# Regrouping of the final combine: fourteen whole pairs and four single batches, with part of the adds moved behind the expert tiles

A Trainium2 kernel in raw Bass, reviewed for correctness before it was run.

## The reference

~~~python
import numpy as np
import jax
import jax.numpy as jnp
def _softmax(x, axis=-1):
    return jax.nn.softmax(x, axis=axis)
def _gelu(x):
    return jax.nn.gelu(x, approximate=True)
def _silu(x):
    return jax.nn.silu(x)
def _sigmoid(x):
    return jax.nn.sigmoid(x)
def _layernorm(x, axis=-1, eps=1e-05):
    m = jnp.mean(x, axis=axis, keepdims=True)
    v = jnp.var(x, axis=axis, keepdims=True)
    return (x - m) / jnp.sqrt(v + eps)
def _scatter_add(tgt, idx, src, axis=0):
    return tgt.at[idx].add(src)
def _segment_sum(src, seg, n):
    return jax.ops.segment_sum(src, seg, n)
kernel_name = 'mk_flamingo_gated_d2_seqx_r4_776502'
def setup_inputs(seed: int=0):
    np.random.seed(seed)
    _w = jnp.asarray
    def _rec_inputs():
        import jax
        import jax.numpy as jnp
        _rk = jax.random.key(seed)
        x = -0.000125 + 0.9999 * jax.random.normal(jax.random.fold_in(_rk, 1), (32, 128, 256), jnp.float32)
        _lenS = 128 - jax.random.randint(jax.random.fold_in(_rk, 7), (32,), 0, max(1, 128 // 4) + 1, jnp.int32)
        _lenS2 = 128 - jax.random.randint(jax.random.fold_in(_rk, 8), (32,), 0, max(1, 128 // 4) + 1, jnp.int32)
        _ctx_1024P = jax.random.normal(jax.random.fold_in(_rk, 11), (32, 16, 256), jnp.float32)
        _ctx_1024c = jax.random.dirichlet(jax.random.fold_in(_rk, 511), 0.3 * jnp.ones((16,), jnp.float32), (32, 128))
        _ctx_1024t = jnp.einsum('bsk,bkd->bsd', _ctx_1024c, _ctx_1024P)
        _ctx_1024t = _ctx_1024t * jax.lax.rsqrt(jnp.mean(jnp.square(_ctx_1024t)) + 1e-12) * 0.953939
        ctx_1024 = -1.52775e-05 + 0.999936 * (_ctx_1024t + 0.3 * jax.random.normal(jax.random.fold_in(_rk, 611), (32, 128, 256), jnp.float32))
        _validS = jnp.arange(128)[None, :] < _lenS[:, None]
        _validS2 = jnp.arange(128)[None, :] < _lenS2[:, None]
        _causal = jnp.tril(jnp.ones((128, 128), dtype=bool))
        mask_BxS2_ik0 = jnp.where(jnp.broadcast_to(_validS2[:, :], (32, 128)), 0, 1).astype(jnp.int32)
        _g = jax.random.normal(jax.random.fold_in(_rk, 9001), (2, 2), jnp.float32)
        _g = jnp.sign(_g) * jnp.maximum(jnp.abs(_g), 1.0) + (_g == 0) * 1.0
        g_xattn = _g[0]
        g_ffn = _g[1]
        return (x, ctx_1024, mask_BxS2_ik0, g_xattn, g_ffn)
    x, ctx_1024, mask_BxS2_ik0, g_xattn, g_ffn = _rec_inputs()
    def _L0_xattn_setup():
        import jax, jax.numpy as jnp
        import numpy as np
        DECAY = 0.9
        key = jax.random.key(seed)
        k1, k2, k3 = jax.random.split(key, 3)
        B, S, D = (8, 1024, 256)
        q = jax.random.normal(k1, (B, S, D), dtype=jnp.float32)
        k = jax.random.normal(k2, (B, S, D), dtype=jnp.float32)
        v = jax.random.normal(k3, (B, S, D), dtype=jnp.float32)
        return {'q': q, 'k': k, 'v': v}
    _L0_xattn_all = _L0_xattn_setup()
    _L0_xattn_in = {k: v for k, v in _L0_xattn_all.items() if k in ()}
    del _L0_xattn_all
    def _L0_ffn_setup():
        import jax, jax.numpy as jnp
        import numpy as np
        B, C, D, O = (4, 1024, 256, 256)
        PROJ = 64
        RANKS = [1, 2, 4, 8]
        E = len(RANKS)
        CLAMP_MAX = float(np.log(1.0 / 0.01))
        def _l2norm(v, axis):
            return v / jnp.maximum(jnp.linalg.norm(v, axis=axis, keepdims=True), 1e-12)
        key = jax.random.key(seed)
        ks = jax.random.split(key, 16)
        inp = {'x': jax.random.normal(ks[0], (B, C, D), dtype=jnp.float32), 'W': jax.random.normal(ks[1], (O, D), dtype=jnp.float32) / np.sqrt(D), 'Wp': jax.random.normal(ks[2], (PROJ, D), dtype=jnp.float32) / np.sqrt(D), 'bp': jnp.zeros((PROJ,), dtype=jnp.float32), 'sim': jax.random.normal(ks[3], (PROJ, E), dtype=jnp.float32) * 0.01, 'temp': jnp.full((1,), np.log(1.0 / 0.5), dtype=jnp.float32)}
        for i, r in enumerate(RANKS):
            inp[f'Wd{i}'] = jax.random.normal(ks[4 + 2 * i], (r, D), dtype=jnp.float32) / r
            inp[f'Wu{i}'] = jax.random.normal(ks[5 + 2 * i], (O, r), dtype=jnp.float32) * 0.01
        return inp
    _L0_ffn_all = _L0_ffn_setup()
    _L0_ffn_in = {k: v for k, v in _L0_ffn_all.items() if k in ('W', 'Wp', 'bp', 'sim', 'temp', 'Wd0', 'Wu0', 'Wd1', 'Wu1', 'Wd2', 'Wu2', 'Wd3', 'Wu3')}
    del _L0_ffn_all
    def _L1_xattn_setup():
        import jax, jax.numpy as jnp
        import numpy as np
        BSZ, QLEN, KLEN = (2, 256, 512)
        QD = KD = VD = HID = 256
        NH = 16
        HD = HID // NH
        SCALE = 1.0 / HD ** 0.5
        NEG_INF = -1e+30
        key = jax.random.key(seed)
        ks = jax.random.split(key, 8)
        query = jax.random.normal(ks[0], (BSZ, QLEN, QD), dtype=jnp.float32)
        k_in = jax.random.normal(ks[1], (BSZ, KLEN, KD), dtype=jnp.float32)
        v_in = jax.random.normal(ks[2], (BSZ, KLEN, VD), dtype=jnp.float32)
        attn_mask = jax.random.randint(ks[3], (BSZ, KLEN), 0, 2, dtype=jnp.int32)
        def xavier(k, fan_in, fan_out):
            lim = (6.0 / (fan_in + fan_out)) ** 0.5
            return jax.random.uniform(k, (fan_in, fan_out), jnp.float32, -lim, lim)
        Wq = xavier(ks[4], QD, HID)
        Wk = xavier(ks[5], KD, HID)
        Wv = xavier(ks[6], VD, HID)
        Wo = xavier(ks[7], HID, QD)
        return {'query': query, 'key': k_in, 'value': v_in, 'attn_mask': attn_mask, 'Wq': Wq, 'Wk': Wk, 'Wv': Wv, 'Wo': Wo}
    _L1_xattn_all = _L1_xattn_setup()
    _L1_xattn_in = {k: v for k, v in _L1_xattn_all.items() if k in ('Wq', 'Wk', 'Wv', 'Wo')}
    del _L1_xattn_all
    def _L1_ffn_setup():
        import jax, jax.numpy as jnp
        import numpy as np
        D, H, E, K = (256, 256, 8, 2)
        def _moe(x, router_w, w_in, b_in, w_out, b_out):
            B, S, Dm = x.shape
            T = B * S
            x2 = x.reshape(T, Dm)
            logits = x2 @ router_w
            probs = jax.nn.softmax(logits, axis=-1)
            top_p, top_e = jax.lax.top_k(probs, K)
            flat_e = top_e.reshape(-1)
            flat_p = top_p.reshape(-1)
            tok = jnp.repeat(jnp.arange(T), K)
            order = jnp.argsort(flat_e)
            se, sp, st = (flat_e[order], flat_p[order], tok[order])
            xd = x2[st]
            N = xd.shape[0]
            h = jnp.zeros((N, H), x.dtype)
            for e in range(E):
                m = (se == e)[:, None]
                h = h + jnp.where(m, jax.nn.gelu(xd @ w_in[e] + b_in[e]), 0.0)
            y = jnp.zeros((N, Dm), x.dtype)
            for e in range(E):
                m = (se == e)[:, None]
                y = y + jnp.where(m, h @ w_out[e] + b_out[e], 0.0)
            y = y * sp[:, None]
            out = jnp.zeros((T, Dm), x.dtype).at[st].add(y)
            return out.reshape(B, S, Dm)
        key = jax.random.key(seed)
        ks = jax.random.split(key, 5)
        s = lambda k, shape, scale: jax.random.normal(k, shape, dtype=jnp.float32) * scale
        return {'input_batch': s(ks[0], (2, 128, D), 1.0), 'router_w': s(ks[1], (D, E), D ** (-0.5)), 'w_in': s(ks[2], (E, D, H), D ** (-0.5)), 'b_in': jnp.zeros((E, H), jnp.float32), 'w_out': s(ks[3], (E, H, D), H ** (-0.5)), 'b_out': jnp.zeros((E, D), jnp.float32)}
    _L1_ffn_all = _L1_ffn_setup()
    _L1_ffn_in = {k: v for k, v in _L1_ffn_all.items() if k in ('router_w', 'w_in', 'b_in', 'w_out', 'b_out')}
    del _L1_ffn_all
    return {'x': x, 'ctx_1024': ctx_1024, 'mask_BxS2_ik0': mask_BxS2_ik0, 'g_xattn': g_xattn, 'g_ffn': g_ffn, 'L0_ffn_W': _L0_ffn_in['W'], 'L0_ffn_Wp': _L0_ffn_in['Wp'], 'L0_ffn_bp': _L0_ffn_in['bp'], 'L0_ffn_sim': _L0_ffn_in['sim'], 'L0_ffn_temp': _L0_ffn_in['temp'], 'L0_ffn_Wd0': _L0_ffn_in['Wd0'], 'L0_ffn_Wu0': _L0_ffn_in['Wu0'], 'L0_ffn_Wd1': _L0_ffn_in['Wd1'], 'L0_ffn_Wu1': _L0_ffn_in['Wu1'], 'L0_ffn_Wd2': _L0_ffn_in['Wd2'], 'L0_ffn_Wu2': _L0_ffn_in['Wu2'], 'L0_ffn_Wd3': _L0_ffn_in['Wd3'], 'L0_ffn_Wu3': _L0_ffn_in['Wu3'], 'L1_xattn_Wq': _L1_xattn_in['Wq'], 'L1_xattn_Wk': _L1_xattn_in['Wk'], 'L1_xattn_Wv': _L1_xattn_in['Wv'], 'L1_xattn_Wo': _L1_xattn_in['Wo'], 'L1_ffn_router_w': _L1_ffn_in['router_w'], 'L1_ffn_w_in': _L1_ffn_in['w_in'], 'L1_ffn_b_in': _L1_ffn_in['b_in'], 'L1_ffn_w_out': _L1_ffn_in['w_out'], 'L1_ffn_b_out': _L1_ffn_in['b_out']}
def reference(x, ctx_1024, mask_BxS2_ik0, g_xattn, g_ffn, L0_ffn_W, L0_ffn_Wp, L0_ffn_bp, L0_ffn_sim, L0_ffn_temp, L0_ffn_Wd0, L0_ffn_Wu0, L0_ffn_Wd1, L0_ffn_Wu1, L0_ffn_Wd2, L0_ffn_Wu2, L0_ffn_Wd3, L0_ffn_Wu3, L1_xattn_Wq, L1_xattn_Wk, L1_xattn_Wv, L1_xattn_Wo, L1_ffn_router_w, L1_ffn_w_in, L1_ffn_b_in, L1_ffn_w_out, L1_ffn_b_out):
    import jax
    import jax.numpy as jnp
    def _L0_xattn_ref(q, k, v):
        import jax, jax.numpy as jnp
        import numpy as np
        DECAY = 0.9
        kv = jnp.swapaxes(k * v, 0, 1)
        def step(r, kv_t):
            r = DECAY * r + kv_t
            return (r, r)
        r0 = jnp.zeros(q.shape[:1] + q.shape[2:], dtype=q.dtype)
        _, rs = jax.lax.scan(step, r0, kv)
        return q * jnp.swapaxes(rs, 0, 1)
    def _L0_ffn_ref(x, W, Wp, bp, sim, temp, Wd0, Wu0, Wd1, Wu1, Wd2, Wu2, Wd3, Wu3):
        import jax, jax.numpy as jnp
        import numpy as np
        B, C, D, O = (4, 1024, 256, 256)
        PROJ = 64
        RANKS = [1, 2, 4, 8]
        E = len(RANKS)
        CLAMP_MAX = float(np.log(1.0 / 0.01))
        def _l2norm(v, axis):
            return v / jnp.maximum(jnp.linalg.norm(v, axis=axis, keepdims=True), 1e-12)
        base = jnp.einsum('bcd,od->bco', x, W)
        xf = x.reshape(-1, x.shape[-1])
        proj = _l2norm(xf @ Wp.T + bp, axis=1)
        simn = _l2norm(sim, axis=0)
        scale = jnp.exp(jnp.minimum(temp, CLAMP_MAX))
        logits = proj @ simn * scale
        lw = jax.nn.softmax(logits, axis=1)
        top1 = jnp.argmax(lw, axis=1)
        ret = jnp.where(jnp.arange(E)[None, :] == top1[:, None], lw, 0.0)
        ret = ret.reshape(x.shape[0], x.shape[1], E)
        downs = (Wd0, Wd1, Wd2, Wd3)
        ups = (Wu0, Wu1, Wu2, Wu3)
        l = jnp.stack([jnp.einsum('bcr,or->bco', jnp.einsum('bcd,rd->bcr', x, d), u) for d, u in zip(downs, ups)], axis=2)
        res = jnp.sum(ret[..., None] * l, axis=2)
        return base + res
    def _L1_xattn_ref(query, key, value, attn_mask, Wq, Wk, Wv, Wo):
        import jax, jax.numpy as jnp
        import numpy as np
        BSZ, QLEN, KLEN = (2, 256, 512)
        QD = KD = VD = HID = 256
        NH = 16
        HD = HID // NH
        SCALE = 1.0 / HD ** 0.5
        NEG_INF = -1e+30
        bsz, qlen, _ = query.shape
        klen = key.shape[1]
        head_q = (query @ Wq).reshape(bsz, qlen, NH, HD)
        head_k = (key @ Wk).reshape(bsz, klen, NH, HD)
        head_v = (value @ Wv).reshape(bsz, klen, NH, HD)
        attn_score = jnp.einsum('bind,bjnd->bijn', head_q, head_k) * SCALE
        mask = (attn_mask == 0)[:, None, :, None]
        attn_score = jnp.where(mask, NEG_INF, attn_score)
        attn_prob = jax.nn.sigmoid(attn_score)
        attn_vec = jnp.einsum('bijn,bjnd->bind', attn_prob, head_v)
        attn_vec = attn_vec.reshape(bsz, qlen, HID)
        return attn_vec @ Wo
    def _L1_ffn_ref(input_batch, router_w, w_in, b_in, w_out, b_out):
        import jax, jax.numpy as jnp
        import numpy as np
        D, H, E, K = (256, 256, 8, 2)
        def _moe(x, router_w, w_in, b_in, w_out, b_out):
            B, S, Dm = x.shape
            T = B * S
            x2 = x.reshape(T, Dm)
            logits = x2 @ router_w
            probs = jax.nn.softmax(logits, axis=-1)
            top_p, top_e = jax.lax.top_k(probs, K)
            flat_e = top_e.reshape(-1)
            flat_p = top_p.reshape(-1)
            tok = jnp.repeat(jnp.arange(T), K)
            order = jnp.argsort(flat_e)
            se, sp, st = (flat_e[order], flat_p[order], tok[order])
            xd = x2[st]
            N = xd.shape[0]
            h = jnp.zeros((N, H), x.dtype)
            for e in range(E):
                m = (se == e)[:, None]
                h = h + jnp.where(m, jax.nn.gelu(xd @ w_in[e] + b_in[e]), 0.0)
            y = jnp.zeros((N, Dm), x.dtype)
            for e in range(E):
                m = (se == e)[:, None]
                y = y + jnp.where(m, h @ w_out[e] + b_out[e], 0.0)
            y = y * sp[:, None]
            out = jnp.zeros((T, Dm), x.dtype).at[st].add(y)
            return out.reshape(B, S, Dm)
        return _moe(input_batch, router_w, w_in, b_in, w_out, b_out)
    x = x + jnp.tanh(g_xattn[0]) * _L0_xattn_ref(_layernorm(x, axis=-1), ctx_1024, ctx_1024)
    x = x + jnp.tanh(g_ffn[0]) * _L0_ffn_ref(_layernorm(x, axis=-1), L0_ffn_W, L0_ffn_Wp, L0_ffn_bp, L0_ffn_sim, L0_ffn_temp, L0_ffn_Wd0, L0_ffn_Wu0, L0_ffn_Wd1, L0_ffn_Wu1, L0_ffn_Wd2, L0_ffn_Wu2, L0_ffn_Wd3, L0_ffn_Wu3)
    x = x + jnp.tanh(g_xattn[1]) * _L1_xattn_ref(_layernorm(x, axis=-1), ctx_1024, ctx_1024, mask_BxS2_ik0, L1_xattn_Wq, L1_xattn_Wk, L1_xattn_Wv, L1_xattn_Wo)
    x = x + jnp.tanh(g_ffn[1]) * _L1_ffn_ref(_layernorm(x, axis=-1), L1_ffn_router_w, L1_ffn_w_in, L1_ffn_b_in, L1_ffn_w_out, L1_ffn_b_out)
    return x
_drawn_inputs = setup_inputs
def setup_inputs(seed=0):
    import zlib
    import numpy as np
    out = dict(_drawn_inputs(seed))
    spreads = {'g_ffn': (-1.0, 0.6),
     'L0_ffn_bp': (0.0, 0.8),
     'L1_ffn_b_in': (0.0, 0.8),
     'L1_ffn_b_out': (0.0, 0.8)}
    factors = {'L0_ffn_Wp': 8.0,
     'L0_ffn_sim': 8.0,
     'L0_ffn_Wd0': 8.0,
     'L0_ffn_Wu0': 8.0,
     'L0_ffn_Wd1': 8.0,
     'L0_ffn_Wu1': 8.0,
     'L0_ffn_Wd2': 8.0,
     'L0_ffn_Wu2': 8.0,
     'L0_ffn_Wd3': 8.0,
     'L0_ffn_Wu3': 8.0,
     'L1_ffn_router_w': 2.701,
     'L1_ffn_w_in': 2.705}
    for name, (base, spread) in spreads.items():
        noise = np.random.default_rng([zlib.crc32(name.encode()), seed]).standard_normal(out[name].shape)
        drawn = base * np.exp(spread * noise) if base else spread * noise
        out[name] = jnp.asarray(drawn.astype(out[name].dtype))
    for name, factor in factors.items():
        out[name] = (out[name] * factor).astype(out[name].dtype)
    return out
~~~

## The kernel before

This version passed the check below.

Parts that the change does not touch are left out, as marked.

~~~python
import math
from contextlib import ExitStack
import concourse.bass as bass
from concourse import mybir
F32 = mybir.dt.float32
F16 = mybir.dt.float16
U32 = mybir.dt.uint32
I32 = mybir.dt.int32
ALU = mybir.AluOpType
ACT = mybir.ActivationFunctionType
AX = mybir.AxisListType.X
BATCH, S, D = 32, 128, 256
KT = D // 128
NP = BATCH // 2
HEADS, HD = 16, 16
PROJ = 64
RANKS = (1, 2, 4, 8)
NA = len(RANKS)
RSUM = sum(RANKS)
SMALL = PROJ + RSUM + NA
NE = 8
PROBS = 2
TOP = 2
TOKENS = BATCH * S
BLK = 256
SUB = BLK // 128
CAP = TOKENS + BLK
TILES = (TOP * TOKENS + NE * (BLK - 1)) // BLK
BLOCKS = SUB * TILES
SPARES = TILES - TOP * TOKENS // BLK
LEFT = BLOCKS * 128
XB, YB, CHUNK = 5, 5, 8
WIDE = D + 1
LN_EPS = 1e-5
CLAMP_MAX = 4.605170185988092
C_BASE, C_K, C_V, C_Q, C_SMALL = 0, 256, 512, 768, 1024
C_ROUTER = C_SMALL + SMALL
WCOLS = C_ROUTER + NE
K_CAP, K_ID = 0, NE
K_TRI = K_ID + NE
K_THR = K_TRI + NE * NE
K_BLK = K_THR + NE * (TOKENS // 128)
EARLY, EARLY_PAIRS = 16, 12
STAGES = (8, EARLY_PAIRS, 14, NP)
PLANNED = EARLY + -(-(TILES - EARLY) // CHUNK) * CHUNK
KCOLS = K_BLK + PLANNED
# ... lines 47 to 49 left out
def build(nc, x, ctx, mask, gates_in, temp, bp, sim, wall, wp, wu, wo, w_in, b_in, w_out, b_out, decay, eye, before,
          routing, y_rows_in, left_rows_in, out):
    st = ExitStack()
    with st:
        def sb(name, shape, dt=F32):
            return st.enter_context(nc.sbuf_tensor(name, shape, dt))
        def bank(name, dt=F32):
            return st.enter_context(nc.psum_tensor(name, [128, 512], dt))
        def sem(name):
            return st.enter_context(nc.semaphore(name))
# ... lines 60 to 125 left out
        def sb(name, shape, dt=F32):
            return pairs.enter_context(nc.sbuf_tensor(name, shape, dt))
        def two(name, shape, dt=F32):
            return [sb(f"{name}{i}", shape, dt) for i in range(2)]
        def right(name, shape, dt=F32):
            return front.enter_context(nc.sbuf_tensor(name, shape, dt, side="right"))
        def right_two(name, shape, dt=F32):
            return [right(f"{name}{i}", shape, dt) for i in range(2)]
        LN = "ABCE"
# ... lines 135 to 197 left out
        def several(name, n, shape, dt=F32):
            return [st.enter_context(nc.sbuf_tensor(f"{name}{i}", shape, dt, side="right")) for i in range(n)]
        xb = several("xb", XB, [128, SUB, WIDE])
        xb_hi = several("xb_hi", 2, [128, KT, BLK], F16)
        xb_lo = several("xb_lo", 2, [128, KT, BLK], F16)
        h_f32 = several("h_f32", 2, [128, KT, BLK])
        h_hi = several("h_hi", 2, [128, KT, BLK], F16)
        h_lo = several("h_lo", 2, [128, KT, BLK], F16)
        y_out = several("y_out", YB, [128, SUB, D])
        y_row = several("y_row", YB, [128, SUB], U32)
        pairs.close()
        rsig = outer("rsig", [128, BATCH, NE])
# ... lines 210 to 215 left out
        top_exp = outer("top_exp", [128, BATCH, TOP])
        y_got = [outer(f"y_got{i}", [128, 2, TOP * D]) for i in range(PICK_BUFS)]
        result = [outer(f"result{i}", [128, 2, D]) for i in range(PICK_BUFS)]
        names = ["R", "T", "J", "F", "G", "S0", "S1", "O"]
        P = {n: bank(f"ps_{n}") for n in names}
# ... lines 221 to 233 left out
        hid_banks = [P[n][:, :].rearrange("p (k s) -> p k s", k=KT) for n in ("F", "S0")]
        y_banks = [P[n][:, :].rearrange("p (b d) -> p b d", b=SUB) for n in ("J", "S1")]
        s_gates = sem("gates_and_temperature_loaded")
        s_sim = sem("similarities_loaded")
# ... lines 238 to 324 left out
        s_y_out = sem("expert_output_made")
        s_y_kept = [sem(f"expert_output_scattered{i}") for i in range(YB)]
        s_got = [sem(f"outputs_loaded{i}") for i in range(PICK_BUFS)]
        s_half = sem("first_choice_added")
        s_scaled = sem("second_choice_scaled")
        s_sum = sem("choices_summed")
        s_fin = sem("output_made")
        s_out = [sem(f"output_stored{i}") for i in range(PICK_BUFS)]
        N_CONST = 5
        N_IOTA = 2 * NA + 1 + 4
        scratch = [nc.dram_tensor(f"parts_scratch{i}", (len(KINDS), 128, KT * 256), F16, kind="Internal").ap()
                   for i in range(2)]
        store_x = nc.dram_tensor("store_x", (NE * CAP + SPARES * BLK, WIDE), F32, kind="Internal").ap()
        store_y = nc.dram_tensor("store_y", (AGAIN + LEFT, D), F32, kind="Internal").ap()
        block = st.enter_context(nc.Block())
        def side(i):
            return 0 if i <= EARLY else (i - EARLY) % 2
        def used_up_to(i):
            return max((j + 1 for j in range(i) if side(j) == side(i)), default=0)
        def plan_reader(eng, line, top):
            row_at, known = LINES.index(line), {}
# ... lines 346 to 354 left out
            def entry(i, ahead=2):
                for j in (i, i + ahead):
                    if j < PLANNED and j not in known and (j < EARLY or i >= EARLY):
                        load(j // CHUNK * CHUNK)
                return known[i]
            return entry
        @block.sync
        def _(sp):
            def rows(t, p):
                return t[2 * p:2 * p + 2].rearrange("b s d -> s b d")
            def load_x(p):
                q = p % 2
# ... lines 367 to 401 left out
                src = (w_in, w_out)[n % 2]
                need(sp, s_ew_lo, n - 1)
                sp.dma_start(w_stage[n % 2][:, :, :], src[n // 2].rearrange("(k p) c -> p k c", p=128))\
                    .then_inc(s_ew[n % 2], 16)
            row_at = plan_reader(sp, "row", NE * CAP + (SPARES - 1) * BLK)
            def load_block(i):
                n = i % XB
                if i == 0:
                    for k in "kqv":
                        sp.wait_ge(s_part[k], NP)
                    for x in range(2):
                        sp.wait_ge(s_scat[x], 16 * 2 * TOP * EARLY_PAIRS // 2)
                if i == EARLY:
                    for x in range(2):
                        sp.wait_ge(s_scat[x], 16 * 2 * TOP * NP // 2)
                    sp.wait_ge(s_spare, 16 * SPARES)
                if i >= XB:
                    sp.wait_ge(s_xb_t, i - XB + 1)
                    sp.wait_ge(s_y_row, i - XB + 1)
                sp.dma_start(xb[n][:, :, :], store_x[bass.ds(row_at(i, 0), BLK), :]
                             .rearrange("(b p) c -> p b c", b=SUB)).then_inc(s_xb[n], 16)
            def load_outputs(n):
                k = n % PICK_BUFS
                need(sp, s_fin, n + 1 - PICK_BUFS)
                need(sp, s_sum, n + 1 - PICK_BUFS)
                if n == 0 or tiles_of(n) > tiles_of(n - 1):
                    for i in range(YB):
                        sp.wait_ge(s_y_kept[i], 16 * SUB * len(range(i, tiles_of(n), YB)))
                at = LEFT + 2 * n * TOP * 128
                sp.dma_start(y_got[k][:, :, :], store_y[at:at + 2 * TOP * 128]
                             .rearrange("(b s k) d -> s b (k d)", b=2, k=TOP)).then_inc(s_got[k], 16)
            def store_pair(n):
                k = n % PICK_BUFS
                if n < 0:
                    return
                sp.wait_ge(s_fin, n + 1)
                sp.wait_ge(s_sum, n + 1)
                sp.dma_start(out[2 * n:2 * n + 2].rearrange("b s d -> s b d"), result[k][:, :, :]).then_inc(s_out[k], 16)
            zero_rows = zeros[:, :].unsqueeze(1).broadcast_to([128, SUB, WIDE])
            def zero_first(e):
                sp.dma_start(store_x[CAP * e:CAP * e + BLK, :].rearrange("(b p) c -> p b c", b=SUB), zero_rows)\
                    .then_inc(s_pad, 16)
            def zero_spare(i):
                at = NE * CAP + BLK * i
                sp.dma_start(store_x[at:at + BLK, :].rearrange("(b p) c -> p b c", b=SUB), zero_rows)\
                    .then_inc(s_spare, 16)
            walls = wall.rearrange("(k p) c -> p k c", p=128)
            def load_weights(loaded, c, end):
                sp.dma_start(w_f32[:, :, c:end], walls[:, :, c:end]).then_inc(loaded, 16)
            def load_ups():
                sp.wait_ge(s_zero, 1)
                for i in range(3):
                    sp.dma_start(wu_f32[32 * i:32 * i + RSUM, :], wu).then_inc(s_wup, 16)
            def load_constants():
                sp.dma_start(mask_i[:, :], mask).then_inc(s_const, 16)
                sp.dma_start(route[:, :], routing).then_inc(s_const, 16)
                sp.dma_start(before_t[:, :], before).then_inc(s_const, 16)
                sp.dma_start(y_rows[:, :, :], y_rows_in).then_inc(s_const, 16)
                sp.dma_start(left_rows[:, :], left_rows_in).then_inc(s_const, 16)
# ... lines 461 to 588 left out
            load_matrix(15)
            keep_parts("k", 14)
            stack_keys(14)
            keep_parts("q", 14)
            keep_parts("k", 15)
            stack_queries(14)
            stack_keys(15)
            zero_spare(5)
            zero_spare(6)
            load_biases()
            load_block(0)
            load_block(1)
            keep_parts("q", 15)
            load_block(2)
            load_block(3)
            stack_queries(15)
            for i in range(4, TILES):
                load_block(i)
                if i >= READ_AT:
                    load_outputs(i - READ_AT)
                    store_pair(i - READ_AT + 1 - PICK_BUFS)
            for n in range(TILES - READ_AT, NP):
                load_outputs(n)
                store_pair(n + 1 - PICK_BUFS)
            for n in range(NP + 1 - PICK_BUFS, NP):
                store_pair(n)
            for i in range(PICK_BUFS):
                sp.wait_ge(s_out[i], 16 * len(range(i, NP, PICK_BUFS)))
        @block.gpsimd
        def _(pool):
            def small_constants():
                pool.memset(minus_half[:, :], -0.5).then_inc(s_set_p, 1)
                at = 0
                for a, r in enumerate(RANKS):
                    pool.memset(adapter_id[:, :, at:at + r], float(NA - a)).then_inc(s_iota, 1)
                    pool.memset(adapter_wt[:, :, a:a + 1], float(NA - a)).then_inc(s_iota, 1)
                    at += r
                pool.memset(ones16[:, :], 1.0).then_inc(s_iota, 1)
                pool.wait_ge(s_set_p, 1)
            def inverse_root(k, p):
                q = p % 2
                pool.wait_ge(s_var[k], p + 1)
                pool.tensor_tensor(rstd[k][q][:, :], var[k][q][:, :], minus_half[:, 0:2], ALU.pow)\
                    .then_inc(s_rstd[k], 1)
            def inverse_norm(p):
                pool.wait_ge(s_norm, p + 1)
                pool.tensor_tensor(inv_norm[:, :], norm2c[:, :], minus_half[:, 0:2], ALU.pow).then_inc(s_inv, 1)
            def squared(p):
                q = p % 2
# ... lines 638 to 653 left out
            def sum_choices(n):
                k = n % PICK_BUFS
                pool.wait_ge(s_half, 2 * n + 2)
                pool.wait_ge(s_scaled, n + 1)
                pool.tensor_tensor(result[k][:, 1, :], result[k][:, 1, :], y_got[k][:, 1, D:TOP * D], ALU.add)\
                    .then_inc(s_sum, 1)
            def keep_block(i, b):
                n = i % YB
                pool.wait_ge(s_y_out, i + 1)
                pool.indirect_dma_start(store_y, bass.IndirectOffsetOnAxis(y_row[n][:, b:b + 1], 0),
                                        y_out[n][:, b, :], None).then_inc(s_y_kept[n], 16)
            def blank_queries(q):
                pool.memset(q_blank[q][:, :], 0.0).then_inc(s_iota, 1)
# ... lines 667 to 855 left out
            keep_block(3, 1)
            scatter(14, 1)
            keep_block(4, 0)
            keep_block(4, 1)
            keep_block(5, 0)
            keep_block(5, 1)
            scatter(14, 2)
            scatter(15, 2)
            scatter(15, 1)
            keep_block(6, 0)
            keep_block(6, 1)
            keep_block(7, 0)
            keep_block(7, 1)
            keep_block(8, 0)
            keep_block(8, 1)
            keep_block(9, 0)
            keep_block(9, 1)
            scatter(15, 0)
            for i in range(10, TILES):
                for b in range(SUB):
                    keep_block(i, b)
                if i >= ADD_AT - 2:
                    sum_choices(i - ADD_AT + 2)
            for n in range(TILES + 2 - ADD_AT, NP):
                sum_choices(n)
        @block.scalar
        def _(act):
            act.dma_start(ident[:, :], eye).then_inc(s_ident, 16)
            act.dma_start(decay_t[:, :], decay).then_inc(s_decay, 16)
            act.dma_start(gates_raw[:, :], gates_in.partition_broadcast(128)).then_inc(s_gates, 16)
            act.dma_start(temp_t[:, :], temp.partition_broadcast(PROJ)).then_inc(s_gates, 16)
            act.dma_start(sim_t[:, :], sim).then_inc(s_sim, 16)
            act.dma_start(bp_col[:, :], bp.rearrange("(p a) -> p a", a=1)).then_inc(s_sim, 16)
            act.dma_start(wp_t[:, :], wp).then_inc(s_sim, 16)
            act.dma_start(small_bias[:, 0:PROJ], bp.partition_broadcast(128)).then_inc(s_small_bias, 16)
            def gates_tanh():
                act.wait_ge(s_gates, 32)
                act.activation(tanh_g[:, :], gates_raw[:, :], ACT.Tanh).then_inc(s_set_a, 1)
            def temperature_exp():
                act.wait_ge(s_set, 1)
                act.activation(temp_e[:, :], temp_e[:, :], ACT.Exp).then_inc(s_set_a, 1)
            def weights_hi(loaded, c, n):
                act.wait_ge(loaded, 16)
                act.activation(w_hi[:, :, c:c + n], w_f32[:, :, c:c + n], ACT.Copy).then_inc(s_whi, 1)
            def hi(k, p, dst):
# ... lines 901 to 918 left out
            def normed_c(p):
                need(act, s_t["C"], p)
                normed("C", p, lambda b: xs[:, 2 * p + b, :], lambda b: xn["C"][:, b, :])
            def normed_e(p):
                need(act, s_scat[p % 2], 16 * 2 * TOP * (p // 2))
                normed("E", p, lambda b: xs[:, 2 * p + b:2 * p + b + 1, :].broadcast_to([128, TOP, D]),
                       lambda b: xn_e[p % 2][:, TOP * b:TOP * b + TOP, 0:D])
            def output_rows(p):
# ... lines 927 to 953 left out
            def gate_sigmoids(p):
                act.wait_ge(s_b, len(B_ORDER) * p + B_ORDER.index("diff") + 1)
                act.activation(lsig[:, :, :], ldiff[:, :, :], ACT.Sigmoid).then_inc(s_lsig, 1)
                act.activation(lsig_n[:, :, :], ldiff[:, :, :], ACT.Sigmoid, scale=-1.0).then_inc(s_lsig, 1)
# ... lines 958 to 976 left out
            def gate_ratios():
                act.wait_ge(s_e, len(E_ORDER) * NP)
                act.activation(rsig[:, :, :], rdiff[:, :, :], ACT.Sigmoid).then_inc(s_rsig, 1)
                act.activation(rsig_n[:, :, :], rdiff[:, :, :], ACT.Sigmoid, scale=-1.0).then_inc(s_rsig, 1)
            def scale_second(n):
                k = n % PICK_BUFS
                act.wait_ge(s_got[k], 16 * (n // PICK_BUFS + 1))
                if n == 0:
                    act.wait_ge(s_gate, 8)
                act.activation(y_got[k][:, 1, D:TOP * D], y_got[k][:, 1, D:TOP * D], ACT.Copy,
                               scale=gate_all[:, 2 * n + 1, 1:2]).then_inc(s_scaled, 1)
            def copy_hi(i):
                q = i % 2
# ... lines 990 to 1416 left out
            output_rows(14)
            output_rows(15)
            copy_hi(2)
            gelu(1)
            hidden_hi(1)
            normed_e(15)
            copy_hi(3)
            gelu(2)
            hidden_hi(2)
            hi_e(15)
            copy_hi(4)
            gelu(3)
            hidden_hi(3)
            gate_ratios()
            for i in range(5, TILES + 1):
                if i < TILES:
                    copy_hi(i)
                gelu(i - 1)
                hidden_hi(i - 1)
                if i >= ADD_AT:
                    scale_second(i - ADD_AT)
            for n in range(TILES + 1 - ADD_AT, NP):
                scale_second(n)
        @block.tensor
        def _(pe):
            def split_mm(o, lhs, rhs, start=True, stop=True, skip=False):
                terms = [(l, r) for l, r in zip(lhs, rhs)]
                seq = []
                for (lh, ll), (rh, rl_) in terms:
                    seq += [(lh, rh), (lh, rl_), (ll, rh)]
                for i, (l, r) in enumerate(seq):
                    ins = pe.matmul(o, l, r, start=start and i == 0, stop=stop and i == len(seq) - 1,
                                    skip_group_check=skip)
                return ins
            def transposes(last, k, p, src):
                if last:
                    pe.wait_ge(s_lo[last[0]], last[1] + 1)
                for i in range(KT):
                    for b in range(2):
                        ins = pe.transpose(bank_t[:, i, b, :], src[:, b, 128 * i:128 * i + 128], ident[:, :])
                ins.then_inc(s_t[k], 1)
            def wcols(k, c, n):
                return w_hi[:, k, c:c + n], w_lo[:, k, c:c + n]
            def halves(xh, xl, b):
                return [(xh[:, k, 128 * b:128 * b + 128], xl[:, k, 128 * b:128 * b + 128]) for k in range(KT)]
            def bank_g_free(last, k):
                if last:
                    pe.wait_ge({"small": s_small_got, "down": s_down_got, "logits": s_logits_got, "rank": s_r}[last[0]],
                               last[1] + 1 if last[0] != "rank" else RANK_STEPS * last[1] + 1)
            def bank_j_free(last, k):
                if last and last[0] == "v":
# ... lines 1468 to 1587 left out
            def transpose_block(i):
                n = i % XB
                pe.wait_ge(s_xb[n], 16 * (i // XB + 1))
                if i == 0:
                    pe.wait_ge(s_moved, 2 * NP)
                need(pe, s_xb_lo, used_up_to(i))
                for b in range(SUB):
                    for k in range(KT):
                        ins = pe.transpose(xb_banks[side(i)][:, k, 128 * b:128 * b + 128],
# ... lines 1597 to 1602 left out
            def copied(name, at):
                reg = pe.alloc_register(name)
                pe.reg_mov(reg, at)
                return bass.RuntimeValue.of_register_unchecked(reg).with_bounds(min_val=at.min_val, max_val=at.max_val)
            def layer1(i, m):
                q = i % 2
                if m == 0:
                    first_at[i] = copied(f"first_at{i}", weights_at(i))
                    if i == 0:
                        pe.wait_ge(s_ew_hi, 2 * NE)
                        pe.wait_ge(s_ew_lo, 2 * NE)
                        pe.wait_ge(s_x2, NP)
                    pe.wait_ge(s_xb_lo, i + 1)
                    need(pe, s_gelu, KT * used_up_to(i))
# ... lines 1617 to 1623 left out
            def layer2(i, b):
                q = i % 2
                if b == 0:
                    second_at[i] = copied(f"second_at{i}", weights_at(i))
                    if i == 0:
                        pe.wait_ge(s_part_lo["q"], NP)
                        pe.wait_ge(s_part_lo["k"], NP)
                        pe.wait_ge(s_v_wide, 2 * NP)
                    pe.wait_ge(s_h_lo, i + 1)
                    need(pe, s_y_out, used_up_to(i))
                at = second_at[i]
                cut = slice(128 * b, 128 * b + 128)
                ins = split_mm(y_banks[side(i)][:, b, :], [(h_hi[q][:, k, cut], h_lo[q][:, k, cut]) for k in range(KT)],
                               [(second_hi[:, bass.ds(at + D * k, D)], second_lo[:, bass.ds(at + D * k, D)])
                                for k in range(KT)])
                if b == SUB - 1:
                    ins.then_inc(s_y, 1)
            def similarity_sums():
# ... lines 1642 to 2129 left out
        def _(dve):
# ... lines 2131 to 2140 left out
            def clamp_temperature():
                dve.wait_ge(s_gates, 32)
                dve.tensor_scalar(temp_e[:, :], temp_t[:, :], CLAMP_MAX, None, ALU.min).then_inc(s_set, 1)
            def square_similarities():
                dve.wait_ge(s_sim, 48)
# ... lines 2146 to 2214 left out
            def b_step(p, n):
                dve.wait_ge(s_b, len(B_ORDER) * p + B_ORDER.index(n) + 1)
            def adapter_logits(p):
                dve.wait_ge(s_inv, p + 1)
# ... lines 2219 to 2270 left out
            def make_x3(p):
                dve.wait_ge(s_o, p + 1)
                dve.scalar_tensor_tensor(out=xs[:, 2 * p:2 * p + 2, :], in0=bank_o, scalar=tanh_g[:, 1:2],
                                         in1=xs[:, 2 * p:2 * p + 2, :], op0=ALU.mult, op1=ALU.add).then_inc(s_x3, 1)
            def statistics_c(p):
                dve.wait_ge(s_x2, p + 1)
# ... lines 2277 to 2280 left out
            def e_step(p, n):
                dve.wait_ge(s_e, len(E_ORDER) * (p + 1) - E_ORDER[::-1].index(n))
            def ids(n):
                return route[:, K_ID:K_ID + NE].unsqueeze(1).broadcast_to([128, n, NE])
# ... lines 2285 to 2350 left out
            def early_plan():
# ... lines 2352 to 2382 left out
                after(7)
                step(dve.tensor_tensor(end[:, 0:k, :], end[:, 0:k, :], ahead[:, 0:k].unsqueeze(2).broadcast_to([128, k, NE]),
                                       ALU.add))
                yield
                after(8)
                step(dve.tensor_tensor(skip[:, 0:c], skip[:, 0:c], flat(added, k), ALU.subtract))
                after(9)
                step(dve.tensor_tensor(passed[:, :, :], flat(end, k).unsqueeze(1).broadcast_to([128, n, c]),
                                       const(K_BLK, n).unsqueeze(2).broadcast_to([128, n, c]), ALU.is_le))
                yield
# ... lines 2393 to 2396 left out
                after(9)
                step(dve.tensor_scalar(capped[:, 1:c + 1], flat(end, k), float(n), None, ALU.min))
                after(12)
                step(dve.tensor_reduce(row_sum[:, 0:n], passed[:, :, :], AX, ALU.add))
# ... lines 2401 to 2435 left out
            def final_plan():
                def step(ins):
                    ins.then_inc(s_plan, 1)
                def after(n):
                    dve.wait_ge(s_plan, EARLY_STEPS + 1 + n)
                n, late, k = PLANNED - EARLY, TILES - EARLY, len(STAGES)
                c = k * NE
                over, gained, passed, beyond, lasts = rooms(q_blank[0], (k, NE, TOKENS // BLK), (k, NE, NE), (n, c),
# ... lines 2444 to 2473 left out
                after(8)
                step(dve.tensor_reduce(end[:, :, :], gained[:, :, :, :], AX, ALU.add))
                after(9)
                step(dve.tensor_tensor(skip[:, :], starts[:, 1:], starts[:, 0:c], ALU.subtract))
                yield
                after(10)
                step(dve.tensor_tensor(end[:, :, :], end[:, :, :], ahead[:, :].unsqueeze(2).broadcast_to([128, k, NE]), ALU.add))
                after(11)
                step(dve.tensor_tensor(skip[:, :], skip[:, :], flat(added, k), ALU.subtract))
                yield
                after(12)
                step(dve.tensor_tensor(passed[:, :, :], flat(end, k).unsqueeze(1).broadcast_to([128, n, c]),
                                       const(K_BLK + EARLY, n).unsqueeze(2).broadcast_to([128, n, c]), ALU.is_le))
                yield
# ... lines 2488 to 2514 left out
                after(21)
                step(dve.tensor_scalar(owner[:, :], owner[:, :], float(NE - 1), None, ALU.min))
                after(22)
                step(dve.tensor_scalar(last_sum[:, :], last_sum[:, :], last_end[:, 0:1], -float(BLK), ALU.add, ALU.add))
                yield
                after(24)
                step(dve.tensor_tensor(table[:, 0, EARLY:PLANNED], row_at[0:1, :], last_sum[0:1, :], ALU.min))
                yield
                after(24)
# ... lines 2524 to 2536 left out
                after(26)
                step(dve.tensor_tensor(is_again[:, :, :], left_rows[:, 0:SUB].unsqueeze(1).broadcast_to([128, late, SUB]),
                                       again[:, 0:late].unsqueeze(2).broadcast_to([128, late, SUB]), ALU.is_lt))
                yield
                after(30)
                step(dve.scalar_tensor_tensor(out=left_rows[:, SUB * EARLY:], in0=is_again[:, :, :].rearrange("p i b -> p (i b)"),
                                              scalar=float(AGAIN), in1=left_rows[:, SUB * EARLY:], op0=ALU.mult,
                                              op1=ALU.add))
                yield
            def choice_gates():
# ... lines 2547 to 2568 left out
                after(6)
                step(dve.tensor_tensor(gate_all[:, :, :], top_exp[:, :, :], rinv[:, :].unsqueeze(2)
                                       .broadcast_to([128, BATCH, TOP]), ALU.mult))
                yield
                after(7)
                step(dve.tensor_scalar(gate_all[:, :, :], gate_all[:, :, :], tanh_g[:, 3:4], None, ALU.mult))
                yield
            def copy_lo(i):
# ... lines 2577 to 2581 left out
            def take_rows(i):
                n = i % YB
                dve.wait_ge(s_xb[i % XB], 16 * (i // XB + 1))
                if i >= YB:
                    dve.wait_ge(s_y_kept[n], 16 * SUB * (i // YB))
                if i == EARLY:
                    dve.wait_ge(s_plan, EARLY_STEPS + 1 + PLAN_STEPS)
                dve.tensor_tensor(y_row[n][:, :].unsqueeze(2), xb[i % XB][:, :, D:WIDE],
                                  left_rows[:, SUB * i:SUB * i + SUB].unsqueeze(2), ALU.max).then_inc(s_y_row, 1)
            def hidden_lo(i):
                q = i % 2
                dve.wait_ge(s_h_hi, i + 1)
                if i >= 2:
                    dve.wait_ge(s_y, i - 1)
                dve.tensor_tensor(h_lo[q][:, :, :], h_f32[q][:, :, :], h_hi[q][:, :, :], ALU.subtract)                    .then_inc(s_h_lo, 1)
            out_biases = bout_t[:, :, :].rearrange("p e d -> p (e d)")
            out_bias_at = plan_reader(dve, "out_bias_at", D * (NE - 1))
            def add_bias(i):
                n, at = i % YB, out_bias_at(i)
                if i == 0:
                    dve.wait_ge(s_eb, 32)
                if i >= YB:
                    dve.wait_ge(s_y_kept[n], 16 * SUB * (i // YB))
                dve.wait_ge(s_y, i + 1)
                dve.tensor_tensor(y_out[n][:, :, :], y_banks[side(i)], out_biases[:, bass.ds(at, D)].unsqueeze(1)
                                  .broadcast_to([128, SUB, D]), ALU.add).then_inc(s_y_out, 1)
            def add_first(n, b):
                k = n % PICK_BUFS
                dve.wait_ge(s_got[k], 16 * (n // PICK_BUFS + 1))
                if n == 0 and b == 0:
                    dve.wait_ge(s_gate, 8)
                if n >= PICK_BUFS:
                    dve.wait_ge(s_out[k], 16 * (n // PICK_BUFS))
                dve.scalar_tensor_tensor(out=result[k][:, b, :], in0=y_got[k][:, b, 0:D],
                                         scalar=gate_all[:, 2 * n + b, 0:1], in1=xs[:, 2 * n + b, :], op0=ALU.mult,
                                         op1=ALU.add).then_inc(s_half, 1)
            def add_second(n):
                k = n % PICK_BUFS
                dve.wait_ge(s_half, 2 * n + 1)
                dve.scalar_tensor_tensor(out=result[k][:, 0, :], in0=y_got[k][:, 0, D:TOP * D],
                                         scalar=gate_all[:, 2 * n, 1:2], in1=result[k][:, 0, :], op0=ALU.mult,
                                         op1=ALU.add).then_inc(s_fin, 1)
            early, final, gates = early_plan(), final_plan(), choice_gates()
            def matrix_lo(n):
                dve.wait_ge(s_ew_hi, n + 1)
                dve.tensor_tensor((win_lo, wout_lo)[n % 2][:, n // 2, :, :], w_stage[n % 2][:, :, :],
                                  (win_hi, wout_hi)[n % 2][:, n // 2, :, :], ALU.subtract).then_inc(s_ew_lo, 1)
            def similarities():
                dve.wait_ge(s_set_t, 1)
                dve.tensor_scalar(sim_sq[:, :], P["O"][0:PROJ, 0:NA], 1e-24, None, ALU.max).then_inc(s_set, 1)
                dve.tensor_scalar(bp_wide[:, :], ones[:, :], bp_col[:, 0:1], None, ALU.mult).then_inc(s_set, 1)
            def scaled_similarities():
                dve.wait_ge(s_set_p, 2)
                dve.wait_ge(s_set_a, 2)
                dve.scalar_tensor_tensor(out=sim_n[:, :], in0=sim_t[:, :], scalar=temp_e[:, 0:1], in1=sim_inv[:, :],
                                         op0=ALU.mult, op1=ALU.mult).then_inc(s_set, 1)
            def small_weights():
                dve.wait_ge(s_set_t, 2)
                dve.wait_ge(s_wrest, 16)
                for k in range(KT):
                    ins = dve.tensor_copy(w_f32[:, k, C_SMALL + PROJ + RSUM:C_ROUTER], P["O"][:, 8 * k:8 * k + NA])
                ins.then_inc(s_set, 1)
                dve.tensor_copy(small_bias[:, PROJ + RSUM:SMALL], P["O"][:, 16:16 + NA]).then_inc(s_set, 1)
# ... lines 2645 to 3598 left out
            hidden_lo(11)
            add_bias(10)
            next(final)
            copy_lo(13)
            take_rows(13)
            hidden_lo(12)
            add_bias(11)
            copy_lo(14)
            next(final)
            take_rows(14)
            hidden_lo(13)
            add_bias(12)
            for i in range(15, TILES + 2):
                if i < TILES:
                    copy_lo(i)
                    take_rows(i)
                if i - 1 < TILES:
                    hidden_lo(i - 1)
                add_bias(i - 2)
                if EARLY + 4 <= i < EARLY + 12:
                    next(gates)
                if i >= ADD_AT:
                    add_first(i - ADD_AT, 0)
                    add_first(i - ADD_AT, 1)
                    add_second(i - ADD_AT)
            for n in range(TILES + 2 - ADD_AT, NP):
                add_first(n, 0)
                add_first(n, 1)
                add_second(n)
KINDS = ("k_hi", "k_lo", "q_hi", "q_lo")
STACKS = {"k": 4, "q": 8}
G_DOWN, G_LOGITS, G_RANK = 192, 320, 336
B_ORDER = ("logits", "max", "diff", "code", "ratio", "win", "exp", "picked", "sum", "down", "top", "gated", "hi")
E_ORDER = ("max", "max", "index", "index", "picks", "diff")
RANK_STEPS = 2
EARLY_STEPS, PLAN_STEPS = 24, 31
AGAIN = LEFT + TOP * TOKENS
LINES = ("row", "weights_at", "bias_at", "out_bias_at")
PICK_BUFS = 5
READ_AT, ADD_AT = 32, 30
def tiles_of(pair):
    stage = min(n for n in STAGES if n > pair)
    return max(EARLY + NE, 2 * stage + NE - 1)
def kernel(**inputs):
    import numpy as np
    import concourse.bacc as bacc
    from concourse.bass_utils import run_bass_kernel_spmd as run
    a = {k: np.asarray(v) for k, v in inputs.items()}
    f = np.float32
    gap = np.zeros((D, NA), f)
    wall = np.concatenate([a["L0_ffn_W"].T, a["L1_xattn_Wk"], a["L1_xattn_Wv"], a["L1_xattn_Wq"],
                           a["L0_ffn_Wp"].T] + [a[f"L0_ffn_Wd{i}"].T for i in range(NA)] + [gap, a["L1_ffn_router_w"]],
                          axis=1)
    wu = np.concatenate([a[f"L0_ffn_Wu{i}"].T for i in range(NA)], axis=0)
    steps = np.arange(S)
    decay = np.where(steps[None, :] >= steps[:, None], 0.9 ** np.maximum(steps[None, :] - steps[:, None], 0), 0.0)
    ex = np.arange(NE)
    lanes = np.arange(128)[:, None]
    rows = [ex * CAP, ex, (ex[None, :] <= ex[:, None]).ravel(),
            np.tile(128 * np.arange(TOKENS // 128), NE), np.arange(PLANNED)]
    routing = np.concatenate([np.broadcast_to(v, (128, v.shape[-1])) for v in rows], axis=1).astype(f)
    arrays = {
# ... lines 3661 to 3667 left out
        "before": (steps[:, None] < steps[None, :]).astype(np.float16), "routing": routing,
        "y_rows": (LEFT + TOP * (128 * np.arange(BATCH)[None, :, None] + lanes[:, :, None]) + np.arange(TOP))
        .reshape(128, NP, 2 * TOP).astype(f),
        "left_rows": (128 * np.arange(BLOCKS)[None, :] + lanes).astype(f),
    }
    nc = bacc.Bacc("TRN2", target_bir_lowering=False, num_devices=1)
    feed, aps = {}, []
    for name, v in arrays.items():
        v = np.ascontiguousarray(v)
        feed[f"in_{name}"] = v
        aps.append(nc.dram_tensor(f"in_{name}", v.shape, mybir.dt.from_np(v.dtype), kind="ExternalInput").ap())
    o = nc.dram_tensor("out_0", (BATCH, S, D), F32, kind="ExternalOutput").ap()
    build(nc, *aps, o)
    r = run(nc, [feed], core_ids=[0])
    return r.results[0]["out_0"]
~~~

## The change

The last stage gathers each token's two expert outputs, weighs them by the gates and adds them to the residual, one pair of batches at a time over a ring of five buffers. The new version keeps the first 14 pairs as units and splits the last two pairs into four single-batch units, so that the tail of loads, adds and stores drains in smaller pieces. Single-batch units need only the Vector engine, which does both adds, so ScalarE and GpSimd stop after unit 13. Only eight units are interleaved with the expert tiles on the Vector and Pool queues; the rest follow once the tiles are finished.

~~~diff
--- before.py
+++ after.py
@@ -419,25 +419,29 @@
                     sp.wait_ge(s_xb_t, i - XB + 1)
                     sp.wait_ge(s_y_row, i - XB + 1)
                 sp.dma_start(xb[n][:, :, :], store_x[bass.ds(row_at(i, 0), BLK), :]
                              .rearrange("(b p) c -> p b c", b=SUB)).then_inc(s_xb[n], 16)
+            def batches(n):
+                first = 2 * n if n < WHOLE else n + WHOLE
+                return first, first + (2 if n < WHOLE else 1)
             def load_outputs(n):
-                k = n % PICK_BUFS
+                k, (b, end) = n % PICK_BUFS, batches(n)
                 need(sp, s_fin, n + 1 - PICK_BUFS)
-                need(sp, s_sum, n + 1 - PICK_BUFS)
-                if n == 0 or tiles_of(n) > tiles_of(n - 1):
+                need(sp, s_sum, min(n + 1 - PICK_BUFS, WHOLE))
+                if n == 0 or tiles_of(b // 2) > tiles_of(batches(n - 1)[0] // 2):
                     for i in range(YB):
-                        sp.wait_ge(s_y_kept[i], 16 * SUB * len(range(i, tiles_of(n), YB)))
-                at = LEFT + 2 * n * TOP * 128
-                sp.dma_start(y_got[k][:, :, :], store_y[at:at + 2 * TOP * 128]
-                             .rearrange("(b s k) d -> s b (k d)", b=2, k=TOP)).then_inc(s_got[k], 16)
+                        sp.wait_ge(s_y_kept[i], 16 * SUB * len(range(i, tiles_of(b // 2), YB)))
+                at = LEFT + b * TOP * 128
+                sp.dma_start(y_got[k][:, 0:end - b, :], store_y[at:at + (end - b) * TOP * 128]
+                             .rearrange("(b s k) d -> s b (k d)", b=end - b, k=TOP)).then_inc(s_got[k], 16)
             def store_pair(n):
                 k = n % PICK_BUFS
                 if n < 0:
                     return
+                b, end = batches(n)
                 sp.wait_ge(s_fin, n + 1)
-                sp.wait_ge(s_sum, n + 1)
-                sp.dma_start(out[2 * n:2 * n + 2].rearrange("b s d -> s b d"), result[k][:, :, :]).then_inc(s_out[k], 16)
+                need(sp, s_sum, min(n + 1, WHOLE))
+                sp.dma_start(out[b:end].rearrange("b s d -> s b d"), result[k][:, 0:end - b, :]).then_inc(s_out[k], 16)
             zero_rows = zeros[:, :].unsqueeze(1).broadcast_to([128, SUB, WIDE])
             def zero_first(e):
                 sp.dma_start(store_x[CAP * e:CAP * e + BLK, :].rearrange("(b p) c -> p b c", b=SUB), zero_rows)\
                     .then_inc(s_pad, 16)
@@ -606,15 +610,15 @@
                 load_block(i)
                 if i >= READ_AT:
                     load_outputs(i - READ_AT)
                     store_pair(i - READ_AT + 1 - PICK_BUFS)
-            for n in range(TILES - READ_AT, NP):
+            for n in range(TILES - READ_AT, UNITS):
                 load_outputs(n)
                 store_pair(n + 1 - PICK_BUFS)
-            for n in range(NP + 1 - PICK_BUFS, NP):
+            for n in range(UNITS + 1 - PICK_BUFS, UNITS):
                 store_pair(n)
             for i in range(PICK_BUFS):
-                sp.wait_ge(s_out[i], 16 * len(range(i, NP, PICK_BUFS)))
+                sp.wait_ge(s_out[i], 16 * len(range(i, UNITS, PICK_BUFS)))
         @block.gpsimd
         def _(pool):
             def small_constants():
                 pool.memset(minus_half[:, :], -0.5).then_inc(s_set_p, 1)
@@ -873,11 +877,11 @@
             scatter(15, 0)
             for i in range(10, TILES):
                 for b in range(SUB):
                     keep_block(i, b)
-                if i >= ADD_AT - 2:
+                if ADD_AT - 2 <= i < ADD_AT - 2 + AMONG:
                     sum_choices(i - ADD_AT + 2)
-            for n in range(TILES + 2 - ADD_AT, NP):
+            for n in range(AMONG, WHOLE):
                 sum_choices(n)
         @block.scalar
         def _(act):
             act.dma_start(ident[:, :], eye).then_inc(s_ident, 16)
@@ -1434,9 +1438,9 @@
                 gelu(i - 1)
                 hidden_hi(i - 1)
                 if i >= ADD_AT:
                     scale_second(i - ADD_AT)
-            for n in range(TILES + 1 - ADD_AT, NP):
+            for n in range(TILES + 1 - ADD_AT, WHOLE):
                 scale_second(n)
         @block.tensor
         def _(pe):
             def split_mm(o, lhs, rhs, start=True, stop=True, skip=False):
@@ -2604,24 +2608,26 @@
                     dve.wait_ge(s_y_kept[n], 16 * SUB * (i // YB))
                 dve.wait_ge(s_y, i + 1)
                 dve.tensor_tensor(y_out[n][:, :, :], y_banks[side(i)], out_biases[:, bass.ds(at, D)].unsqueeze(1)
                                   .broadcast_to([128, SUB, D]), ALU.add).then_inc(s_y_out, 1)
+            def token_at(n, b):
+                return 2 * n + b + 1 if n < WHOLE else n + WHOLE + 1
             def add_first(n, b):
-                k = n % PICK_BUFS
+                k, at = n % PICK_BUFS, token_at(n, b) - 1
                 dve.wait_ge(s_got[k], 16 * (n // PICK_BUFS + 1))
                 if n == 0 and b == 0:
                     dve.wait_ge(s_gate, 8)
                 if n >= PICK_BUFS:
                     dve.wait_ge(s_out[k], 16 * (n // PICK_BUFS))
                 dve.scalar_tensor_tensor(out=result[k][:, b, :], in0=y_got[k][:, b, 0:D],
-                                         scalar=gate_all[:, 2 * n + b, 0:1], in1=xs[:, 2 * n + b, :], op0=ALU.mult,
-                                         op1=ALU.add).then_inc(s_half, 1)
+                                         scalar=gate_all[:, at, 0:1], in1=xs[:, at, :], op0=ALU.mult, op1=ALU.add)\
+                    .then_inc(s_half, 1)
             def add_second(n):
-                k = n % PICK_BUFS
-                dve.wait_ge(s_half, 2 * n + 1)
+                k, at = n % PICK_BUFS, token_at(n, 0) - 1
+                dve.wait_ge(s_half, token_at(n, 0))
                 dve.scalar_tensor_tensor(out=result[k][:, 0, :], in0=y_got[k][:, 0, D:TOP * D],
-                                         scalar=gate_all[:, 2 * n, 1:2], in1=result[k][:, 0, :], op0=ALU.mult,
-                                         op1=ALU.add).then_inc(s_fin, 1)
+                                         scalar=gate_all[:, at, 1:2], in1=result[k][:, 0, :], op0=ALU.mult, op1=ALU.add)\
+                    .then_inc(s_fin, 1)
             early, final, gates = early_plan(), final_plan(), choice_gates()
             def matrix_lo(n):
                 dve.wait_ge(s_ew_hi, n + 1)
                 dve.tensor_tensor((win_lo, wout_lo)[n % 2][:, n // 2, :, :], w_stage[n % 2][:, :, :],
@@ -3616,15 +3622,18 @@
                     hidden_lo(i - 1)
                 add_bias(i - 2)
                 if EARLY + 4 <= i < EARLY + 12:
                     next(gates)
-                if i >= ADD_AT:
+                if ADD_AT <= i < ADD_AT + AMONG:
                     add_first(i - ADD_AT, 0)
                     add_first(i - ADD_AT, 1)
                     add_second(i - ADD_AT)
-            for n in range(TILES + 2 - ADD_AT, NP):
+            for n in range(AMONG, WHOLE):
                 add_first(n, 0)
                 add_first(n, 1)
+                add_second(n)
+            for n in range(WHOLE, UNITS):
+                add_first(n, 0)
                 add_second(n)
 KINDS = ("k_hi", "k_lo", "q_hi", "q_lo")
 STACKS = {"k": 4, "q": 8}
 G_DOWN, G_LOGITS, G_RANK = 192, 320, 336
@@ -3634,9 +3643,10 @@
 EARLY_STEPS, PLAN_STEPS = 24, 31
 AGAIN = LEFT + TOP * TOKENS
 LINES = ("row", "weights_at", "bias_at", "out_bias_at")
 PICK_BUFS = 5
-READ_AT, ADD_AT = 32, 30
+READ_AT, ADD_AT, AMONG = 32, 30, 8
+WHOLE, UNITS = NP - 2, NP + 2
 def tiles_of(pair):
     stage = min(n for n in STAGES if n > pair)
     return max(EARLY + NE, 2 * stage + NE - 1)
 def kernel(**inputs):
~~~

## The check

The check is the build for the chip, then a run in the instruction-level simulator with its race detector on. The run must end, and the outputs must be finite and agree with the reference within bounds. The ways it can end:

A. it passes
B. a data race: two accesses to the same memory (SBUF, PSUM or DRAM) that nothing orders, a PSUM bank conflict among them
C. a semaphore race: a wait that different increments can meet, or an increment or clear that is not ordered with a wait and can change what the wait sees
D. deadlock or hang: instructions wait on each other for ever, whether the build finds the cycle, the simulator stops, or the run times out
E. NaN or inf turns up in an output or on the way
F. wrong values: finite, but they differ from the reference by more than the check allows
G. a read of memory that was never written or still holds another tile's data, or an access out of bounds
H. the build refuses the kernel: no space, an operand or instruction that the hardware rules do not allow, or a check of the builder such as low-precision accumulation
I. the chip stops the program with an error

## The review, before the run

The constants give TILES = 39, NP = 16, WHOLE = 14, UNITS = 18, AMONG = 8, PICK_BUFS = 5 and LEFT = 9984. The hidden lines are taken not to use the combine semaphores, and `need` is taken to skip counts of zero or less, as its other uses suggest.

**Coverage.** `batches(n)` gives 2n and 2n+1 for n < 14, then n+14 = 28, 29, 30, 31. `token_at(n, b) - 1` gives the same indices, so gates, `xs`, source rows and output rows agree.
- DVE runs units 0–7 at i = 30..37, then 8–13, then 14–17.
- Pool runs sums 0–7 at i = 28..35, then 8–13.
- ACT scales 0–9 in its loop (i = 30..39), then 10–13.
- SP loads 0–6 in its loop and 7–17 after it. It stores 0–2, then 3–13, then 14–17.

No unit is missing or repeated.

**`s_half`.** Whole units add two and single units add one. Before unit 14 the count is 28, and `dve.wait_ge(s_half, token_at(n, 0))` asks for 29, 30, 31 and 32 for units 14–17. Each value is met only by that unit's own `add_first`. Pool's `2 * n + 2` is used only below 14.

**`s_sum` and `s_scaled`.** Both stop at 14. `min(n + 1, WHOLE)` and `min(n + 1 - PICK_BUFS, WHOLE)` never ask for more.

**`y_got` reuse.** `load_outputs(n)` waits for `s_fin` and `s_sum` at n−4. Loads 14–17 replace units 9–12, which are all whole. `s_sum` therefore covers the ACT and Pool accesses and the `b = 1` `add_first`, and `s_fin` covers the rest. Nothing reloads after a single unit.

**`result` reuse.** `add_first` waits for `s_out[k]` at 16·(n//5). Unit 14 needs 32 from stores 4 and 9. Units 15, 16 and 17 need 48 from stores {0,5,10}, {1,6,11} and {2,7,12}. A single unit's store reads only `[:, 0:1, :]`, which `s_fin` orders. The final waits of 4, 4, 4, 3 and 3 stores match `range(i, 18, 5)`.

**`s_got`.** Unit 14 waits for 48 (loads 4, 9, 14). Unit 15 waits for 64 (0, 5, 10, 15). A later load of the same slot cannot start until the earlier unit's readers have finished, so no other increment can meet these waits.

**Reads of `store_y`.** `tiles_of` takes the pair index `b // 2`: 24 tiles for pairs 0–7, 31 for 8–11, 35 for 12–13 and 39 for 14–15. The comparison with the previous unit fires at n = 8, 12 and 14. At 14 it waits for every tile, and SP's program order carries that to 15–17.

**Deadlock, the place that deserves the least trust.** Three queues were reordered.
- Pool's sum 7 at i = 35 needs DVE unit 7 at i = 37. That unit needs load 7 and store 2, which need `s_fin` and `s_sum` of 3.
- DVE at i = 38 needs tiles 31 and 33 kept. Pool reaches them after sums 2 and 4, which need DVE only up to i = 34.
- ACT's `scale_second(8)` comes before `gelu(38)`. Load 8 needs 31 tiles kept, and store 3 ahead of it needs `s_fin` and `s_sum` of 4, that is DVE i = 33.
- `scale_second(9)` comes after `hidden_hi(38)`. Load 9 needs unit 4, DVE i = 34.
- In SP's tail, store 8 needs unit 8, whose load 8 and store 3 are already issued. Store n needs only load n and store n−5, both earlier in the queue, through n = 17.

No cycle appears.

**Shapes.** For a single unit, `"(b s k) d -> s b (k d)"` with b = 1 gives [128, 1, 512] against `y_got[k][:, 0:1, :]`. The store is [128, 1, 256] on both sides. The new global names are resolved when `build` is called.

**Numerics.** Batches 29 and 31 move from ACT scale plus Pool add to one DVE multiply-add in fp32, with a difference of rounding only. No new uninitialised read arises, because the half that is not loaded is not read.

Chances: A 94%, B 1.5%, C 0.5%, D 2%, E 0.3%, F 0.8%, G 0.4%, H 0.4%, I 0.1%.

Forecast: A

## The result

The version passed the check. It also gave the right result on a Trainium2 chip.

## Which parts matter

Each of these was run through the same check:

- the change without its part at lines 437 to 616 (from `sp.wait_ge(s_fin, n + 1)`) of the kernel before: deadlocked ("DeadlockException: Deadlock detected! / simulate(): machine quiescent with 5 timeline(s) still parked — deadlock: /   core 0 I-13227: parked on SemWait { wait: SyncWait { sync_type: semaphore, id: 243, ant_name: Some("outputs_loaded1"), wait_mode: sem_ge_imm, wait_value: Some(64), wait_reg: None }, receive_overhead_ns: 11 }")
- the change without its part at lines 2616 to 3620 (from `scalar=gate_all[:, 2 * n + b, 0:1], in1=xs[:, 2 * n + b, :], op0=ALU.m`) of the kernel before: was refused by the build ("IndexError: index 32 for dimension 1 is out of range [0, 32) for [128, 32, 2]. Note bass does not support negative indexing. /   line 3690, in kernel: build(nc, *aps, o) /   line 2133, in build: @block.vector")

## Why

The change renumbers the last stage: 14 units of two batches, then 4 of one. It needs every producer and consumer to number the units alike, with ScalarE and Pool stopping after unit 13, and no wait to ask for a count that nobody supplies.

**The unit-to-batch map.** SP uses `first = 2 * n if n < WHOLE else n + WHOLE`. The Vector engine uses `token_at(n, b) - 1`. Both give 2n and 2n+1 below 14, and 28 to 31 for units 14 to 17.
- The run without the part at lines 2616 to 3620 puts back `gate_all[:, 2 * n + b, 0:1]` while units 16 and 17 are still issued. Unit 16 with b = 0 then asks for index 32 of `[128, 32, 2]`, and the build refuses it.
- By the same formula unit 15 would take index 30 where 29 is right. That is in range, so this build check could not catch it alone. A wrong map that stays in range was not run.

**Loads against adds.** In the passing version SP's tail is `for n in range(TILES - READ_AT, UNITS)`, so loads 7 to 17 follow the seven in the loop. Slot 1 takes loads 1, 6, 11 and 16, which make 64, the count that `add_first(16, 0)` asks for.
- The run without the part at lines 437 to 616 has the old bound NP = 16. In code order SP issues load 15 last and then only stores. On the Vector queue units 14 and 15 precede unit 16.
- Unit 16's wait for 64 on `outputs_loaded1` is the parked wait in the tool's message. Slot 1 stops at 48 because load 16 is not in SP's code.

**Sums against stores.** Pool stops after sum 13, so `s_sum` ends at 14. The line `need(sp, s_sum, min(n + 1, WHOLE))` asks for 14 from units 14 to 17, which need no Pool add.
- The old line `sp.wait_ge(s_sum, n + 1)` would ask for 15 at store 14, and no sum follows. By reading, SP parks there in that same run, but the printed message does not show it.
- The similar cap in `load_outputs` never takes effect: the largest request there is 17 − 4 = 13.

**`s_half`.** The whole units leave 28. Single units add one each, and `dve.wait_ge(s_half, token_at(n, 0))` asks for 29 to 32. The old `2 * n + 1` would ask for 29 at unit 14, which is met, but for 31 at unit 15, where only 30 is reachable. That slip alone was not run.

**Buffer reuse.** Loads 14 to 17 overwrite the slots of units 9 to 12. The waits on `s_fin` and `s_sum` at n − 4 cover all their readers and the ScalarE write. `add_first` waits for the earlier store of its `result` slot: 32 on slot 4 for unit 14, and 48 for units 15 to 17. A single unit writes, reads and stores row 0 only.

**Source rows.** The comparison of `tiles_of(b // 2)` with the previous unit fires at units 8, 12 and 14. At 14 it requires all 39 tiles. Units 15 to 17 follow in SP's program order.

**Not settled.** Each run left out a group of edits, so the store's cap and the longer SP loops were not tested apart. No run shows whether `AMONG` at 8 is needed for correctness. Counting finds no cycle with it, and the pass agrees.

## On a chip

The version also gave the right result on a Trainium2 chip, so what stays open is whether other runs, with other DMA timings, hold as well. The DMA skill page says that two DMAs in flight on one semaphore can satisfy a wait before the first has fully landed; by the code, the combine stage has for each buffer slot one semaphore for its loads and another for its stores, and a slot is reloaded only after its readers are done. Nothing shown tests repeated chip runs.

## The review in hindsight

The forecast was right. What decided it was counting every unit on every queue ("Units 15, 16 and 17 need 48 from stores {0,5,10}, {1,6,11} and {2,7,12}", "Unit 15 waits for 64 (0, 5, 10, 15)") and checking that the two index maps agree. The runs with a part left out failed at points of the kind those checks cover, though the review named neither: unit 16's wait for 64 on slot 1, and index 32 of `gate_all`.

The treatment of `s_sum` was correct but uneven. It put the two caps together as if they did the same work. The one in `load_outputs` never takes effect, since its largest request is 13, while the one in `store_pair` lowers requests of 15 to 18 to the 14 that Pool supplies. Saying so would have marked which line the tail's progress rests on. The deadlock section spoke of three reordered queues; by the diff the place of the adds among the tiles moves on the Vector and Pool queues, while ScalarE and SP change only their bounds. It followed chosen trips of these queues, not every one, and found no cycle.

## What to carry to other kernels

When a change alters how many units a pipeline has, count each engine's trips against every semaphore it waits on: in the run where SP kept the old bound, the Vector engine waited for ever on a load that was not in SP's code. If some units skip an engine, the waits on that engine's semaphore must ask for no more than the increments that are made on it, and a wait or an explicit drain must cover the work done in its place, as the wait on `s_fin` does here. Put every index by batch through the same unit-to-batch map and work out its value for each regrouped unit; the run with the old gate index was refused at 32, but unit 15's wrong 30 is in range.
